# A change to a kernel

A Trainium2 kernel in raw Bass. Each change is traced through the code before it is run; then its result is given, and at the end why.

## The inputs

From the reference program:

~~~python
kernel_name = 'mk_xattn_ffn_d1_seqx_r4_5a819e'
~~~

The reference program's inputs, by name, type and shape:

~~~text
x: float32 [128, 128, 256]
ctx_1024: float32 [128, 128, 256]
L0_xattn_Wq: float32 [256, 256]
L0_xattn_bq: float32 [256]
L0_xattn_Wk: float32 [256, 256]
L0_xattn_bk: float32 [256]
L0_xattn_Wv: float32 [256, 256]
L0_xattn_bv: float32 [256]
L0_xattn_rel_emb: float32 [16, 249]
L0_ffn_gate_w: float32 [16, 256]
L0_ffn_Wg: float32 [16, 512, 256]
L0_ffn_Wu: float32 [16, 512, 256]
L0_ffn_Wd: float32 [16, 256, 512]
L0_ffn_Ws_g: float32 [512, 256]
L0_ffn_Ws_u: float32 [512, 256]
L0_ffn_Ws_d: float32 [256, 512]
~~~

## The kernel

This version passes the check below. Parts that the changes do not touch are left out, as marked.

~~~python
import concourse.bass as bass
from concourse import mybir
from contextlib import ExitStack
B, S, D = 128, 128, 256
H = 16
DK = D // H
E = 16
F = 512
CAP = S * 2 // E
P = 128
DC = D // P
FC = F // P
G = 4
GH = H // G
VW = DK + 1
# ... lines 16 to 18 left out
RELS = 2 * S - 1
# ... lines 20 to 24 left out
AX = mybir.AxisListType
def head_of(group, j):
    return (j // 2) * (H // 2) + 2 * group + j % 2
def wait(eng, sem, n):
    if not (isinstance(n, int) and n <= 0):
        eng.wait_ge(sem, n)
def count(eng, n):
    if not isinstance(n, int):
        eng.compute_val(n)
# ... lines 34 to 45 stand in the diff
    return not isinstance(b, int) or b < n
def attention_phase(nc, sem, x, ctx_in, wq, wk, wv, bq, bk, bv, rel, gate, x1_d, xn_d, lg_d):
    with ExitStack() as ctx:
        def sb(name, shape, dt=fp32):
            return ctx.enter_context(nc.sbuf_tensor(name, shape, dt))
        def pb(name, shape):
            return ctx.enter_context(nc.psum_tensor(name, shape, fp32))
        ident = sb("a_ident", [P, P])
        flip = sb("flip", [P, P])
        wq_s = sb("wq_s", [P, DC, D])
        wk_s = sb("wk_s", [P, DC, D])
        wv_s = sb("wv_s", [P, DC, D])
        gate_s = sb("gate_s", [P, DC, E])
        bq_s = sb("bq_s", [P, DC])
        bk_s = sb("bk_s", [P, DC])
        bv_row = sb("bv_row", [1, D])
        bv_all = sb("bv_all", [P, D])
        bias_in = sb("bias_in", [P, H, S])
        nbias = sb("nbias", [P, G, GH, S])
        parity = sb("parity", [P, 2])
        ppow = sb("ppow", [P, 1])
# ... lines 67 to 73 stand in the diff
        rs1 = [sb(f"rs1{s}", [P, 2]) for s in range(2)]
        xcT = [sb(f"xcT{s}", [P, 4, P]) for s in range(2)]
        qm = [sb(f"qm{s}", [P, DC, 2, P]) for s in range(2)]
        kT = [sb(f"kT{s}", [P, DC, P]) for s in range(2)]
        v1 = [sb(f"v1{s}", [P, H, VW]) for s in range(2)]
        sc = [sb(f"sc{s}", [P, G, GH, S]) for s in range(2)]
        nmax = [sb(f"nmax{s}", [P, G, GH]) for s in range(2)]
        pr = [sb(f"pr{s}", [P, G, GH, S]) for s in range(2)]
        pT = [sb(f"pT{s}", [P, G, GH, S]) for s in range(2)]
        rinv = [sb(f"rinv{s}", [P, H]) for s in range(2)]
        att = [sb(f"att{s}", [P, D]) for s in range(2)]
        x1 = [sb(f"x1{s}", [P, D]) for s in range(2)]
        st2 = [sb(f"st2{s}", [P, 6]) for s in range(2)]
        mv2 = [sb(f"mv2{s}", [P, 2]) for s in range(2)]
# ... lines 88 to 98 stand in the diff
        flip_made = sem("flip_made")
        flipped = sem("flipped")
        const_pool = sem("const_pool")
        const_dve = sem("const_dve")
        x_ld = [sem(f"x_ld{s}") for s in range(2)]
        c_ld = [sem(f"c_ld{s}") for s in range(2)]
        xb_done = sem("xb_done")
        stats1 = sem("stats1")
        var1 = sem("var1")
        eps1 = sem("eps1")
        rstd1 = sem("rstd1")
        xn_done = sem("xn_done")
        t_done = sem("t_done")
        xcT_done = sem("xcT_done")
        qk_done = sem("qk_done")
        v_done = sem("v_done")
        q_done = sem("q_done")
        kT_done = sem("kT_done")
        v1_done = sem("v1_done")
        s_done = sem("s_done")
        max_done = sem("max_done")
        exp_done = sem("exp_done")
        pt_done = sem("pt_done")
        pT_done = sem("pT_done")
        av_done = sem("av_done")
        rinv_done = sem("rinv_done")
        att_done = sem("att_done")
        x1_done = sem("x1_done")
# ... lines 127 to 130 left out
        x2_done = sem("x2_done")
        x2t_done = sem("x2t_done")
        x2T_done = sem("x2T_done")
        lgp_done = sem("lgp_done")
        lg_done = sem("lg_done")
        x1_st = [sem(f"x1_st{s}") for s in range(2)]
# ... lines 137 to 143 stand in the diff
            n_const = 0
            for dst, src in ((wq_s, wq), (wk_s, wk), (wv_s, wv)):
                sp.dma_start(dst[:, :, :], src.rearrange("(c p) n -> p c n", p=P)).then_inc(const_ld, 16)
            sp.dma_start(gate_s[:, :, :], gate.rearrange("(c p) n -> p c n", p=P)).then_inc(const_ld, 16)
            with nc.allow_non_contiguous_dma(reason="a bias vector is spread over the partitions once"):
                sp.dma_start(bq_s[:, :], bq.rearrange("(c p) -> p c", p=P)).then_inc(const_ld, 16)
                sp.dma_start(bk_s[:, :], bk.rearrange("(c p) -> p c", p=P)).then_inc(const_ld, 16)
            sp.dma_start(bv_row[:, :], bv.rearrange("(a n) -> a n", a=1)).then_inc(const_ld, 16)
            for h in range(H):
                win = bass.AP(rel.tensor, h * RELS, [[1, P], [1, S]])
                sp.dma_start(bias_in[:, h, :], win).then_inc(const_ld, 16)
# ... lines 155 to 196 stand in the diff
        @block.gpsimd
        def _(pool):
            pool.memset(ident[:, :], 0.0).then_inc(ident0, 1)
            pool.memset(flip[:, :], 0.0).then_inc(ident0, 1)
            pool.memset(parity[:, :], 0.0).then_inc(par0, 1)
            pool.memset(ppow[:, :], -0.5)
            pool.memset(epsc[:, :], EPS)
# ... lines 204 to 206 left out
            pool.affine_select(out=ident[:, :], in_=ident[:, :], compare_op=ALU.not_equal, fill=1.0,
                               base=0, pattern=[[-1, P]], channel_multiplier=1).then_inc(const_pool, 1)
            pool.wait_ge(const_ld, 16 * (7 + H))
# ... lines 210 to 249 stand in the diff
            pe.wait_ge(const_pool, 1)
            pe.wait_ge(flip_made, 1)
            for g in range(G):
                for j in range(GH):
                    last = pe.matmul(s_ps[g][:, j, :], flip[:, :], bias_in[:, head_of(g, j), :], start=True, stop=True)
# ... lines 255 to 311 stand in the diff
                if g == 0:
# ... lines 313 to 420 stand in the diff
                dve.memset(v1[s][:, :, DK:VW], 1.0).then_inc(const_dve, 1)
            dve.wait_ge(const_pool, 2)
            dve.wait_ge(par0, 1)
            blocks = ident[:, :].rearrange("p (a j d) -> p j a d", j=2, d=DK)
            for j in range(2):
                dve.tensor_reduce(parity[:, j:j + 1], blocks[:, j, :, :], AX.XY, ALU.add).then_inc(const_dve, 1)
            dve.wait_ge(const_dve, 4)
            dve.tensor_scalar(parity[:, :], parity[:, :], -float(DK) ** -0.5, None, ALU.mult).then_inc(const_dve, 1)
            dve.wait_ge(const_ld, 16 * (7 + H))
            dve.wait_ge(flipped, 1)
            for g in range(G):
                last = dve.tensor_copy(nbias[:, g, :, :], s_ps[g][:, :, :])
# ... lines 433 to 519 stand in the diff
        tot = sb("r_sum", [P, S])
        inv = sb("r_inv", [P, S])
        place = sb("r_place", [P, E, CAP], u32)
# ... lines 523 to 530 left out
        step = sem("r_step")
        exp_done = sem("r_exp_done")
# ... lines 533 to 536 left out
        def _(sp):
            sp.dma_start(raw[:, :, :], lg_d[:, :, :]).then_inc(lg_ld, 16)
        @block.gpsimd
        def _(pool):
            pool.memset(ident[:, :], 0.0).then_inc(zeroed, 1)
            pool.iota(first_row[:, :], pattern=[[0, 1]], base=0, channel_multiplier=S).then_inc(rows_made, 1)
            pool.wait_ge(zeroed, 1)
            pool.affine_select(out=ident[:, :], in_=ident[:, :], compare_op=ALU.not_equal, fill=1.0,
                               base=0, pattern=[[-1, P]], channel_multiplier=1).then_inc(ident_made, 1)
# ... lines 546 to 552 stand in the diff
            pe.wait_ge(places, 1)
            for half in range(HALF):
                last = pe.transpose(idx_ps[:, half, :], place_f[:, half * P:(half + 1) * P], ident[:, :])
# ... lines 556 to 575 stand in the diff
            dve.wait_ge(step, 5 + E)
            for e in range(E):
                dve.max_index(place[:, e, 0:8], wts[:, e, 0:8], score[:, e, :]).then_inc(step, 1)
            for e in range(E):
                dve.match_replace(rest[:, e, :], wts[:, e, 0:8], score[:, e, :], -1.0).then_inc(step, 1)
            dve.wait_ge(step, 5 + 3 * E)
            for e in range(E):
                dve.max(wts[:, e, 8:16], rest[:, e, :]).then_inc(step, 1)
            dve.wait_ge(step, 5 + 4 * E)
            for e in range(E):
                dve.max_index(place[:, e, 8:16], wts[:, e, 8:16], rest[:, e, :]).then_inc(step, 1)
            dve.wait_ge(rows_made, 1)
            dve.wait_ge(step, 5 + 5 * E)
# ... lines 589 to 591 left out
            dve.tensor_scalar(gidx[:, :], place_f[:, :], first_row_f[:, :], None, ALU.add)
            dve.wait_ge(turned, 1)
            dve.tensor_copy(idx_col[:, :, :], idx_ps[:, :, :])
def expert_phase(nc, sem, xn_rows, wg, wu, wd, gidx, wts, eo_d):
    Q = 4
    R = CAP // Q
    N = R * P
    with ExitStack() as ctx:
        def sb(name, shape, dt=fp32):
            return ctx.enter_context(nc.sbuf_tensor(name, shape, dt))
        def pb(name, shape):
            return ctx.enter_context(nc.psum_tensor(name, shape, fp32))
        ident = sb("e_ident", [P, P])
        raw = [sb(f"e_raw{k}", [P, DC * F]) for k in range(3)]
# ... lines 606 to 654 left out
        def rounds(n, s):
            return n // 2 + 1 if isinstance(n, int) else (n - s) // 2 + 1
# ... lines 657 to 665 left out
            def body(e, es, q):
                n = Q * e + q
                sp.wait_ge(ya_done, n + 1)
                sp.wait_ge(yb_done, n + 1)
                sp.dma_start(eo_d[:, e, q * R:(q + 1) * R, :], yo[q % 2][:, :, :]).then_inc(y_st[q % 2], 16)
                if q > 0 and below(e, E - 2):
                    load_weight(e + 2, q - 1)
# ... lines 673 to 676 left out
        def _(pool):
            pool.memset(ident[:, :], 0.0).then_inc(ident0, 1)
# ... lines 679 to 686 left out
            def gather(n, e, es, q):
                ready, used = count(pool, e + 1), count(pool, n - 1)
                pool.wait_ge(ident_made, 1)
                if q == 0:
                    pool.wait_ge(idx_done, ready)
                wait(pool, xt_done, used)
# ... lines 693 to 700 left out
            def body(e, es, q):
                n = Q * e + q
                if q == 1 and below(e, E - 1):
                    indices(e + 1, 1 - es)
                if q < Q - 2:
                    gather(n + 2, e, es, q + 2)
                elif below(e, E - 1):
                    gather(n + 2, e + 1, 1 - es, q + 2 - Q)
                for f in range(FC):
                    ready, used = count(pool, FC * n + f + 1), count(pool, n - 1)
                    pool.wait_ge(hhi_done, ready)
                    if f == 0:
                        wait(pool, y_done, used)
                    pool.tensor_tensor(hlo[q % 2][:, f, :], hid[f % 2][:, :], hhi[q % 2][:, f, :].bitcast(fp32),
                                       ALU.subtract).then_inc(hlo_done, 1)
# ... lines 716 to 753 left out
            def body(e, es, q):
                n = Q * e + q
                up(n, e, es, q, 0)
                if q > 0:
                    down(n - 1, es, q - 1)
                elif at_least(e, 1):
                    down(n - 1, 1 - es, Q - 1)
                up(n, e, es, q, 1)
                if below(e, E - 1) or q < Q - 1:
                    slots_T(n + 1, (q + 1) % Q)
                up(n, e, es, q, 2)
                up(n, e, es, q, 3)
# ... lines 766 to 768 left out
        def _(act):
# ... lines 770 to 773 left out
            def out_half(n, e, es, q):
# ... lines 775 to 778 left out
                for r in range(R // 2):
                    last = act.activation(yo[q % 2][:, r, :], y_ps[:, r, :], ACT.Copy,
                                          scale=w_e[es][:, q * R + r:q * R + r + 1])
# ... lines 782 to 792 left out
            def body(e, es, q):
                n = Q * e + q
                hidden(n, q, 0)
                hidden_hi(n, q, 0)
                if q > 0:
                    out_half(n - 1, e, es, q - 1)
                elif at_least(e, 1):
                    out_half(n - 1, e - 1, 1 - es, Q - 1)
                hidden(n, q, 1)
                hidden_hi(n, q, 1)
                if below(e, E - 1) or q < Q - 1:
                    slots_hi(n + 1, (q + 1) % Q)
                hidden(n, q, 2)
                hidden_hi(n, q, 2)
                hidden(n, q, 3)
                hidden_hi(n, q, 3)
# ... lines 809 to 844 left out
            def body(e, es, q):
                n = Q * e + q
                product(n, q, 0)
                if q > 0:
                    out_half(n - 1, e, es, q - 1)
                elif at_least(e, 1):
                    out_half(n - 1, e - 1, 1 - es, Q - 1)
                product(n, q, 1)
                if below(e, E - 1) or q < Q - 1:
                    slots_lo(n + 1, (q + 1) % Q)
                product(n, q, 2)
                product(n, q, 3)
                if below(e, E - 1):
                    if q == 0:
                        shares(e + 1, 1 - es)
                    else:
                        weight_parts(e + 1, 1 - es, q - 1)
            steps(dve, body)
            out_half(E * Q - 1, E - 1, 1, Q - 1)
def shared_phase(nc, sem, xn_d, x1_d, sg, su, sd, idx_col, eo_d, out):
    Q = 4
# ... lines 866 to 868 left out
    with ExitStack() as ctx:
        def sb(name, shape, dt=fp32):
            return ctx.enter_context(nc.sbuf_tensor(name, shape, dt))
        def pb(name, shape):
            return ctx.enter_context(nc.psum_tensor(name, shape, fp32))
        ident = sb("s_ident", [P, P])
        tok_i = sb("s_tok_i", [P, S], u32)
        tok = sb("s_tok", [P, S])
        raw = [sb(f"s_raw{k}", [P, DC * F]) for k in range(3)]
# ... lines 878 to 901 left out
        x_ld = [sem(f"s_x_ld{s}") for s in range(2)]
# ... lines 903 to 925 left out
        def rounds(n, s):
            return n // 2 + 1 if isinstance(n, int) else (n - s) // 2 + 1
        eo_v = eo_d.rearrange("b (h e) r d -> (e r) h b d", h=HALF)
        @block.sync
        def _(sp):
            def load(n, s):
                rows = bass.ds(n * Q, Q)
# ... lines 933 to 944 left out
            def body(n, s):
                sp.wait_ge(o_done, n + 1)
                sp.dma_start(out[bass.ds(n * Q, Q)].rearrange("b t d -> t b d"), yo[s][:, :, :]).then_inc(o_st[s], 16)
                if below(n, STEPS - 2):
                    load(n + 2, s)
# ... lines 950 to 953 left out
        def _(pool):
# ... lines 955 to 959 left out
            def body(n, s):
                for f in range(FC):
                    ready, used = count(pool, FC * n + f + 1), count(pool, n - 1)
                    pool.wait_ge(hhi_done, ready)
                    if f == 0:
                        wait(pool, y_done, used)
                    pool.tensor_tensor(hlo[s][:, f, :], hid[f % 2][:, :], hhi[s][:, f, :].bitcast(fp32),
                                       ALU.subtract).then_inc(hlo_done, 1)
            steps(pool, body)
        @block.tensor
        def _(pe):
            pe.wait_ge(ident_made, 1)
            def tokens_T(n, s):
                pe.wait_ge(x_ld[s], 16 * rounds(n, s))
# ... lines 974 to 991 left out
            def down(n, s):
                pe.wait_ge(hlo_done, FC * (n + 1))
                pe.wait_ge(eo_ld[s], 16 * HALF * rounds(n, s))
# ... lines 995 to 1008 left out
            def body(n, s):
                up(n, s, 0)
                if at_least(n, 1):
                    down(n - 1, 1 - s)
                up(n, s, 1)
                if below(n, STEPS - 1):
                    tokens_T(n + 1, 1 - s)
                up(n, s, 2)
                up(n, s, 3)
# ... lines 1018 to 1020 left out
        def _(act):
            def tokens_hi(n, s):
                act.wait_ge(xt_done, n + 1)
                wait(act, gu_done, FC * (n - 1))
                act.activation(xhi[s][:, :, :], x_ps[:, :, :], ACT.Copy).then_inc(xhi_done, 1)
# ... lines 1026 to 1029 left out
            def hidden_hi(n, s, f):
# ... lines 1031 to 1033 left out
                act.activation(hhi[s][:, f, :], hid[f % 2][:, :], ACT.Copy).then_inc(hhi_done, 1)
            tokens_hi(0, 0)
            def body(n, s):
                hidden(n, s, 0)
                hidden_hi(n, s, 0)
                hidden(n, s, 1)
                hidden_hi(n, s, 1)
                if below(n, STEPS - 1):
                    tokens_hi(n + 1, 1 - s)
                hidden(n, s, 2)
                hidden_hi(n, s, 2)
                hidden(n, s, 3)
                hidden_hi(n, s, 3)
            steps(act, body)
        @block.vector
        def _(dve):
            for k in range(3):
                dve.wait_ge(w_ld[k], 16)
                dve.tensor_copy(whi[k][:, :], raw[k][:, :]).then_inc(whi_done, 1)
                dve.wait_ge(whi_done, k + 1)
                dve.tensor_tensor(wlo[k][:, :], raw[k][:, :], whi[k][:, :].bitcast(fp32),
                                  ALU.subtract).then_inc(wlo_done, 1)
# ... lines 1056 to 1058 left out
            def tokens_lo(n, s):
                dve.wait_ge(xhi_done, n + 1)
                wait(dve, gu_done, FC * (n - 1))
                dve.tensor_tensor(xlo[s][:, :, :], x_ps[:, :, :], xhi[s][:, :, :].bitcast(fp32),
                                  ALU.subtract).then_inc(xlo_done, 1)
            def one_hot(n, s):
                wait(dve, y_done, n - 1)
                for half in range(HALF):
                    last = dve.tensor_tensor(
                        hot[s][:, half, :, :], tok[:, :].rearrange("p (o t) -> p o t", o=1).to_broadcast([P, Q, S]),
                        idx_col[:, half, bass.ds(n * Q, Q)].rearrange("p (b o) -> p b o", o=1)
                        .to_broadcast([P, Q, S]), ALU.is_equal)
                last.then_inc(hot_done, 1)
            def product(n, s, f):
                dve.wait_ge(gelu_done, FC * n + f + 1)
                wait(dve, hlo_done, FC * n + f - 1)
                dve.tensor_tensor(hid[f % 2][:, :], u_ps[f % 2][:, :], act_g[f % 2][:, :],
                                  ALU.mult).then_inc(hid_done, 1)
            def finish(n, s):
                dve.wait_ge(y_done, n + 1)
                dve.wait_ge(r_ld[s], 16 * rounds(n, s))
                if at_least(n, 2):
                    dve.wait_ge(o_st[s], 16 * (rounds(n, s) - 1))
                dve.tensor_tensor(yo[s][:, :, :], y_ps[:, :, :], res[s][:, :, :], ALU.add).then_inc(o_done, 1)
            tokens_lo(0, 0)
            def body(n, s):
                product(n, s, 0)
                if at_least(n, 1):
                    finish(n - 1, 1 - s)
                product(n, s, 1)
                if below(n, STEPS - 1):
                    tokens_lo(n + 1, 1 - s)
                product(n, s, 2)
                one_hot(n, s)
                product(n, s, 3)
            steps(dve, body)
            finish(STEPS - 1, 1)
# ... lines 1096 to 1102 stand in the diff
            return ctx.enter_context(nc.semaphore(name))
        attention_phase(nc, sem, x, ctx_in, wq, wk, wv, bq, bk, bv, rel, gate, x1_d, xn_d, lg_d)
        gidx = ctx.enter_context(nc.sbuf_tensor("gidx", [P, E * CAP], u32))
        wts = ctx.enter_context(nc.sbuf_tensor("wts", [P, E, CAP], fp32))
        idx_col = ctx.enter_context(nc.sbuf_tensor("idx_col", [P, E * CAP // P, B], fp32))
        routing_phase(nc, sem, lg_d, gidx, wts, idx_col)
        expert_phase(nc, sem, xn_d.rearrange("b t d -> (b t) d"), wg, wu, wd, gidx, wts, eo_d)
        shared_phase(nc, sem, xn_d, x1_d, sg, su, sd, idx_col, eo_d, out)
# ... lines 1111 to 1113 left out
def kernel(**inputs):
# ... lines 1115 to 1122 left out
    at = [j + n_rel if j < 0 else min(j, n_rel - 1) for j in range(MAXLEN - S, MAXLEN - S + RELS)]
    laid["L0_xattn_rel_emb"] = np.ascontiguousarray(rel[:, at[::-1]])
    nc = bacc.Bacc("TRN2", target_bir_lowering=False, num_devices=1)
    args = [nc.dram_tensor(f"in_{n}", laid[n].shape, mybir.dt.from_np(laid[n].dtype), kind="ExternalInput").ap()
            for n in _INS]
    out = nc.dram_tensor("out_0", (B, S, D), fp32, kind="ExternalOutput").ap()
# ... lines 1129 to 1131 left out
~~~

## The check

Each version is built for the chip and then run in the instruction-level simulator with its race detector on. The run must end, and the outputs must be finite and agree with the reference within bounds. A version can fail by a data race, a semaphore race, a deadlock, NaN or inf, wrong values, a read of memory that it has not written, or a refusal by the build. The simulator fills memory that was never written with NaN and refuses most reads of bytes that still belong to an earlier tile. The race detector takes semaphore waits and drains, with what follows from them, as order. Queue order serves between TensorE's matmuls and transposes, except in the row-tile case below; on another engine it does not order a compute instruction's write after an earlier compute instruction's read, whatever the distance. It also counts as data races, when nothing orders them, two engines on one PSUM bank and 32-partition quadrant, reads included; two matmuls from different row tiles of one tiling mode into one bank and quadrant; and two Pool instructions in which different Q7 cores both read or both write the same 16 partitions, the cores being counted from each operand's start partition. A wait on an engine's compute instruction covers its earlier compute instructions. Most reads of SBUF or PSUM bytes last written under another tensor's name are refused, padding included.

## Change 1, to the kernel above

~~~diff
--- before.py
+++ after.py
@@ -34,12 +34,12 @@
     return n
 def batches(eng, body):
     for b in range(4):
-        body(b, b % 2)
-    with eng.Fori(2, B // 2 - 1) as i:
-        for s in range(2):
-            body(2 * i + s, s)
-    for b in range(B - 2, B):
-        body(b, b % 2)
+        body(b, b)
+    with eng.Fori(1, B // 4 - 1) as i:
+        for s in range(4):
+            body(4 * i + s, s)
+    for b in range(B - 4, B):
+        body(b, b % 4)
 def at_least(b, n):
     return not isinstance(b, int) or b >= n
 def below(b, n):
@@ -67,7 +67,7 @@
         epsc = sb("epsc", [P, 1])
         xt = [sb(f"xt{s}", [P, D]) for s in range(2)]
         ct = [sb(f"ct{s}", [P, D]) for s in range(2)]
-        xb = [sb(f"xb{s}", [P, D]) for s in range(2)]
+        xb = [sb(f"xb{s}", [P, D]) for s in range(4)]
         xn = [sb(f"xn{s}", [P, D]) for s in range(2)]
         st1 = [sb(f"st1{s}", [P, 6]) for s in range(2)]
         mv1 = [sb(f"mv1{s}", [P, 2]) for s in range(2)]
@@ -88,11 +88,13 @@
         rs2 = [sb(f"rs2{s}", [P, 2]) for s in range(2)]
         x2 = [sb(f"x2{s}", [P, D]) for s in range(2)]
         x2T = [sb(f"x2T{s}", [P, DC, P]) for s in range(2)]
-        lg = [sb(f"lg{s}", [E, S]) for s in range(2)]
+        lg = [sb(f"lg{s}", [P, E]) for s in range(2)]
         s_ps = [pb(f"s_ps{g}", [P, GH, S]) for g in range(G)]
         front = pb("front", [P, 4, P])
-        ring = [pb("ringA", [P, 4, P]), pb("ringB", [P, 4, P])]
-        o_ps = pb("o_ps", [P, H, VW])
+        ring = [pb(f"ring{k}", [P, 4, P]) for k in range(2)]
+        o_ps = pb("o_ps", [P, H * VW + E])
+        o_heads = o_ps[:, 0:H * VW].rearrange("p (h d) -> p h d", d=VW)
+        o_logits = o_ps[:, H * VW:H * VW + E]
         const_ld = sem("const_ld")
         ident0 = sem("ident0")
         par0 = sem("par0")
@@ -137,7 +139,7 @@
         x2_st = [sem(f"x2_st{s}") for s in range(2)]
         lg_st = [sem(f"lg_st{s}") for s in range(2)]
         def rounds(b, s):
-            return b // 2 + 1 if isinstance(b, int) else (b - s) // 2 + 1
+            return b // 2 + 1 if isinstance(b, int) else (b - s % 2) // 2 + 1
         block = ctx.enter_context(nc.Block())
         @block.sync
         def _(sp):
@@ -155,42 +157,37 @@
             def load_x(b, s):
                 wait(sp, xn_done, b - 1)
                 wait(sp, xb_done, b - 1)
-                sp.dma_start(xt[s][:, :], x[b]).then_inc(x_ld[s], 16)
+                sp.dma_start(xt[s % 2][:, :], x[b]).then_inc(x_ld[s % 2], 16)
             def load_ctx(b, s):
                 wait(sp, t_done, b - 1)
-                sp.dma_start(ct[s][:, :], ctx_in[b]).then_inc(c_ld[s], 16)
-            load_x(0, 0)
-            load_ctx(0, 0)
-            load_x(1, 1)
-            load_ctx(1, 1)
-            load_x(2, 0)
+                sp.dma_start(ct[s % 2][:, :], ctx_in[b]).then_inc(c_ld[s % 2], 16)
+            for b in range(2):
+                load_x(b, b)
+                load_ctx(b, b)
+            load_x(2, 2)
+            load_ctx(2, 2)
+            load_x(3, 3)
             def store_rows(b, s):
                 sp.wait_ge(x1_done, b + 1)
-                sp.dma_start(x1_d[b], x1[s][:, :]).then_inc(x1_st[s], 16)
+                sp.dma_start(x1_d[b], x1[s % 2][:, :]).then_inc(x1_st[s % 2], 16)
                 sp.wait_ge(x2_done, b + 1)
-                sp.dma_start(xn_d[b], x2[s][:, :]).then_inc(x2_st[s], 16)
+                sp.dma_start(xn_d[b], x2[s % 2][:, :]).then_inc(x2_st[s % 2], 16)
             def store_logits(b, s):
                 sp.wait_ge(lg_done, b + 1)
-                sp.dma_start(lg_d[b], lg[s][:, :]).then_inc(lg_st[s], 16)
+                sp.dma_start(lg_d[b], lg[s % 2][:, :]).then_inc(lg_st[s % 2], 16)
             def body(b, s):
+                if below(b, B - 4):
+                    load_x(b + 4, s)
                 if below(b, B - 3):
-                    load_x(b + 3, 1 - s)
-                if below(b, B - 2):
-                    load_ctx(b + 2, s)
+                    load_ctx(b + 3, s + 3)
                 if at_least(b, 1):
-                    store_rows(b - 1, 1 - s)
-                if at_least(b, 2):
-                    store_logits(b - 2, s)
-            for b in range(4):
-                body(b, b % 2)
-            with sp.Fori(2, B // 2 - 2) as i:
-                for s in range(2):
-                    body(2 * i + s, s)
-            for b in range(B - 4, B):
-                body(b, b % 2)
-            store_rows(B - 1, 1)
-            store_logits(B - 2, 0)
-            store_logits(B - 1, 1)
+                    store_rows(b - 1, s - 1)
+                if at_least(b, 3):
+                    store_logits(b - 3, s - 3)
+            batches(sp, body)
+            store_rows(B - 1, 3)
+            for b in range(B - 3, B):
+                store_logits(b, b % 4)
             for s in range(2):
                 for done in (x1_st[s], x2_st[s], lg_st[s]):
                     sp.wait_ge(done, 16 * B // 2)
@@ -210,40 +207,42 @@
             pool.partition_broadcast(bv_all[:, :], bv_row[0:1, :], channels=P).then_inc(const_pool, 1)
             pool.wait_ge(const_pool, 2)
             def keep_residual(b, s):
-                pool.wait_ge(x_ld[s], 16 * rounds(b, s))
-                wait(pool, x1_done, b - 1)
-                pool.tensor_tensor(xb[s][:, :], xt[s][:, :], bv_all[:, :], ALU.add).then_inc(xb_done, 1)
+                pool.wait_ge(x_ld[s % 2], 16 * rounds(b, s))
+                wait(pool, x1_done, b - 3)
+                pool.tensor_tensor(xb[s % 4][:, :], xt[s % 2][:, :], bv_all[:, :], ALU.add).then_inc(xb_done, 1)
             def inverse_root(b, s, stats, mv, rs, eps, rstd):
                 pool.wait_ge(stats, b + 1)
-                pool.tensor_tensor(rs[s][:, 1:2], mv[s][:, 1:2], epsc[:, :], ALU.add).then_inc(eps, 1)
+                pool.tensor_tensor(rs[s % 2][:, 1:2], mv[s % 2][:, 1:2], epsc[:, :], ALU.add).then_inc(eps, 1)
                 pool.wait_ge(eps, b + 1)
-                pool.tensor_tensor(rs[s][:, 0:1], rs[s][:, 1:2], ppow[:, :], ALU.pow).then_inc(rstd, 1)
-            keep_residual(0, 0)
-            inverse_root(0, 0, stats1, mv1, rs1, eps1, rstd1)
-            keep_residual(1, 1)
-            inverse_root(1, 1, stats1, mv1, rs1, eps1, rstd1)
+                pool.tensor_tensor(rs[s % 2][:, 0:1], rs[s % 2][:, 1:2], ppow[:, :], ALU.pow).then_inc(rstd, 1)
+            for b in range(3):
+                keep_residual(b, b)
+                inverse_root(b, b, stats1, mv1, rs1, eps1, rstd1)
+            def residual(b, s):
+                pool.wait_ge(att_done, b + 1)
+                if at_least(b, 2):
+                    pool.wait_ge(x1_st[s % 2], 16 * (rounds(b, s) - 1))
+                pool.tensor_tensor(x1[s % 2][:, :], att[s % 2][:, :], xb[s % 4][:, :], ALU.add).then_inc(x1_done, 1)
             def second_norm(b, s):
                 inverse_root(b, s, stats2, mv2, rs2, eps2, rstd2)
                 ready, used, stored = count(pool, b + 1), count(pool, b - 1), count(pool, 16 * (rounds(b, s) - 1))
                 pool.wait_ge(const_pool, 2)
                 pool.wait_ge(rstd2, ready)
                 wait(pool, x2t_done, used)
-                wait(pool, x2_st[s], stored)
-                pool.tensor_scalar(x2[s][:, :], x1[s][:, :], mv2[s][:, 0:1], rs2[s][:, 0:1],
+                wait(pool, x2_st[s % 2], stored)
+                pool.tensor_scalar(x2[s % 2][:, :], x1[s % 2][:, :], mv2[s % 2][:, 0:1], rs2[s % 2][:, 0:1],
                                    ALU.subtract, ALU.mult).then_inc(x2_done, 1)
             def body(b, s):
                 if at_least(b, 1):
-                    second_norm(b - 1, 1 - s)
-                if below(b, B - 2):
-                    inverse_root(b + 2, s, stats1, mv1, rs1, eps1, rstd1)
-                pool.wait_ge(att_done, b + 1)
-                if at_least(b, 2):
-                    pool.wait_ge(x1_st[s], 16 * (rounds(b, s) - 1))
-                pool.tensor_tensor(x1[s][:, :], att[s][:, :], xb[s][:, :], ALU.add).then_inc(x1_done, 1)
-                if below(b, B - 2):
-                    keep_residual(b + 2, s)
+                    residual(b - 1, s - 1)
+                if below(b, B - 3):
+                    keep_residual(b + 3, s + 3)
+                    inverse_root(b + 3, s + 3, stats1, mv1, rs1, eps1, rstd1)
+                if at_least(b, 1):
+                    second_norm(b - 1, s - 1)
             batches(pool, body)
-            second_norm(B - 1, 1)
+            residual(B - 1, 3)
+            second_norm(B - 1, 3)
         @block.tensor
         def _(pe):
             pe.wait_ge(const_ld, 16 * (7 + H))
@@ -255,57 +254,52 @@
             last.then_inc(flipped, 1)
             def transposes(b, s):
                 pe.wait_ge(xn_done, b + 1)
-                pe.wait_ge(c_ld[s], 16 * rounds(b, s))
-                wait(pe, q_done, 4 * b)
-                wait(pe, kT_done, b)
+                pe.wait_ge(c_ld[s % 2], 16 * rounds(b, s))
+                wait(pe, v1_done, b - 1)
+                wait(pe, x2T_done, b - 4)
                 for c in range(DC):
-                    pe.transpose(front[:, c, :], xn[s][:, c * P:(c + 1) * P], ident[:, :])
+                    pe.transpose(front[:, c, :], xn[s % 2][:, c * P:(c + 1) * P], ident[:, :])
                 for c in range(DC):
-                    last = pe.transpose(front[:, DC + c, :], ct[s][:, c * P:(c + 1) * P], ident[:, :])
+                    last = pe.transpose(front[:, DC + c, :], ct[s % 2][:, c * P:(c + 1) * P], ident[:, :])
                 last.then_inc(t_done, 1)
             def project_qk(b, s):
                 pe.wait_ge(xcT_done, b + 1)
                 for w, o in ((wq_s, 0), (wk_s, DC)):
                     for m in range(DC):
                         for c in range(DC):
-                            last = pe.matmul(front[:, o + m, :], w[:, c, m * P:(m + 1) * P], xcT[s][:, o + c, :],
-                                             start=c == 0, stop=c == DC - 1)
+                            last = pe.matmul(front[:, o + m, :], w[:, c, m * P:(m + 1) * P],
+                                             xcT[s % 2][:, o + c, :], start=c == 0, stop=c == DC - 1)
                 last.then_inc(qk_done, 1)
             def project_v(b, s):
-                wait(pe, lg_done, b - 2)
-                wait(pe, pT_done, 4 * b - 5)
-                out = ring[1][:, 0:2, :].rearrange("p a n -> p (a n)")
+                pe.wait_ge(xcT_done, b + 1)
+                wait(pe, kT_done, b + 2 if below(b, B - 1) else B)
+                out = front[:, 0:DC, :].rearrange("p a n -> p (a n)")
                 for c in range(DC):
-                    last = pe.matmul(out, xcT[s][:, DC + c, :], wv_s[:, c, :], start=c == 0, stop=c == DC - 1)
+                    last = pe.matmul(out, xcT[s % 2][:, DC + c, :], wv_s[:, c, :], start=c == 0, stop=c == DC - 1)
                 last.then_inc(v_done, 1)
-            def scores(b, s):
-                if isinstance(b, int) and b == 0:
-                    pe.wait_ge(const_dve, 6)
-                wait(pe, max_done, H * b)
-                pe.wait_ge(q_done, 4 * (b + 1))
-                pe.wait_ge(kT_done, b + 1)
+            def rows_T(b, s):
+                pe.wait_ge(x2_done, b + 1)
+                for c in range(DC):
+                    last = pe.transpose(front[:, DC + c, :], x2[s % 2][:, c * P:(c + 1) * P], ident[:, :])
+                last.then_inc(x2t_done, 1)
+            def scores(b, s, pair):
+                wait(pe, max_done, H * (b - 1) + 2 * GH * (pair + 1))
+                if pair == 0:
+                    if isinstance(b, int) and b == 0:
+                        pe.wait_ge(const_dve, 6)
+                    pe.wait_ge(q_done, 4 * (b + 1))
+                    pe.wait_ge(kT_done, b + 1)
                 for j in range(GH):
-                    for g in range(G):
+                    for g in (2 * pair, 2 * pair + 1):
                         rows = slice(32 * g, 32 * g + 32)
-                        last = pe.matmul(s_ps[g][:, j, :], qm[s][rows, j // 2, j % 2, :], kT[s][rows, j // 2, :],
-                                         start=True, stop=True)
+                        last = pe.matmul(s_ps[g][:, j, :], qm[s % 2][rows, j // 2, j % 2, :],
+                                         kT[s % 2][rows, j // 2, :], start=True, stop=True)
                 last.then_inc(s_done, 1)
             def probs_T(b, s, g):
                 pe.wait_ge(exp_done, H * b + GH * (g + 1))
-                if g == 1:
-                    pe.wait_ge(pT_done, 4 * b + 1)
-                elif g == 2:
-                    if below(b, B - 1):
-                        pe.wait_ge(v1_done, b + 2)
-                    if at_least(b, 3):
-                        pe.wait_ge(x2T_done, b - 2)
-                elif g == 3:
-                    pe.wait_ge(pT_done, 4 * b + 2)
-                else:
-                    wait(pe, pT_done, 4 * b)
-                bank = ring[1] if g == 2 else ring[0]
+                wait(pe, pT_done, 4 * b + g - 1)
                 for j in range(GH):
-                    last = pe.transpose(bank[:, j, :], pr[s][:, g, j, :], ident[:, :])
+                    last = pe.transpose(ring[g % 2][:, j, :], pr[s % 2][:, g, j, :], ident[:, :])
                 last.then_inc(pt_done, 1)
             def weigh_values(b, s, g):
                 pe.wait_ge(pT_done, 4 * b + g + 1)
@@ -313,108 +307,112 @@
                     pe.wait_ge(v1_done, b + 1)
                     wait(pe, att_done, b)
                 for j in range(GH):
-                    last = pe.matmul(o_ps[:, head_of(g, j), :], pT[s][:, g, j, :], v1[s][:, head_of(g, j), :],
-                                     start=True, stop=True)
+                    last = pe.matmul(o_heads[:, head_of(g, j), :], pT[s % 2][:, g, j, :],
+                                     v1[s % 2][:, head_of(g, j), :], start=True, stop=True)
                 if g == G - 1:
                     last.then_inc(av_done, 1)
-            def rows_T(b, s):
-                pe.wait_ge(x2_done, b + 1)
-                pe.wait_ge(pT_done, 4 * b + 7 if not isinstance(b, int) or b < B - 1 else 4 * B)
-                for c in range(DC):
-                    last = pe.transpose(ring[1][:, c, :], x2[s][:, c * P:(c + 1) * P], ident[:, :])
-                last.then_inc(x2t_done, 1)
             def logits(b, s):
                 pe.wait_ge(x2T_done, b + 1)
                 for c in range(DC):
-                    last = pe.matmul(ring[1][0:E, 2, :], gate_s[:, c, :], x2T[s][:, c, :],
-                                     start=c == 0, stop=c == DC - 1)
+                    last = pe.matmul(o_logits, x2T[s % 2][:, c, :], gate_s[:, c, :], start=c == 0, stop=c == DC - 1)
                 last.then_inc(lgp_done, 1)
             transposes(0, 0)
             project_qk(0, 0)
-            project_v(0, 0)
-            scores(0, 0)
+            pe.wait_ge(kT_done, 1)
+            out = front[:, 0:DC, :].rearrange("p a n -> p (a n)")
+            for c in range(DC):
+                last = pe.matmul(out, xcT[0][:, DC + c, :], wv_s[:, c, :], start=c == 0, stop=c == DC - 1)
+            last.then_inc(v_done, 1)
+            scores(0, 0, 0)
+            scores(0, 0, 1)
+            pe.wait_ge(v1_done, 1)
+            transposes(1, 1)
+            project_qk(1, 1)
             def body(b, s):
+                if at_least(b, 1):
+                    weigh_values(b - 1, s - 1, G - 1)
+                if below(b, B - 2):
+                    pe.wait_ge(kT_done, b + 2)
+                    transposes(b + 2, s + 2)
                 if below(b, B - 1):
-                    transposes(b + 1, 1 - s)
-                if at_least(b, 2):
-                    logits(b - 2, s)
+                    scores(b + 1, s + 1, 0)
                 probs_T(b, s, 0)
-                if below(b, B - 1):
-                    project_qk(b + 1, 1 - s)
-                    project_v(b + 1, 1 - s)
+                if below(b, B - 2):
+                    project_qk(b + 2, s + 2)
                 probs_T(b, s, 1)
                 weigh_values(b, s, 0)
                 probs_T(b, s, 2)
                 weigh_values(b, s, 1)
+                if below(b, B - 1):
+                    project_v(b + 1, s + 1)
+                if at_least(b, 2):
+                    rows_T(b - 2, s - 2)
+                if below(b, B - 1):
+                    scores(b + 1, s + 1, 1)
                 probs_T(b, s, 3)
-                if below(b, B - 1):
-                    scores(b + 1, 1 - s)
                 weigh_values(b, s, 2)
-                weigh_values(b, s, 3)
-                if at_least(b, 1):
-                    rows_T(b - 1, 1 - s)
+                if at_least(b, 2):
+                    logits(b - 2, s - 2)
             batches(pe, body)
-            logits(B - 2, 0)
-            pe.wait_ge(lg_done, B - 1)
-            rows_T(B - 1, 1)
-            logits(B - 1, 1)
+            weigh_values(B - 1, 3, G - 1)
+            for b in range(B - 2, B):
+                pe.wait_ge(x2T_done, b)
+                rows_T(b, b % 4)
+                pe.wait_ge(att_done, B)
+                pe.wait_ge(lg_done, b)
+                logits(b, b % 4)
         @block.scalar
         def _(act):
             def front_T(b, s):
                 act.wait_ge(t_done, b + 1)
                 wait(act, v_done, b - 1)
-                act.activation(xcT[s][:, :, :], front[:, :, :], ACT.Copy).then_inc(xcT_done, 1)
+                act.activation(xcT[s % 2][:, :, :], front[:, :, :], ACT.Copy).then_inc(xcT_done, 1)
             def keys(b, s):
                 act.wait_ge(q_done, 4 * (b + 1))
-                wait(act, s_done, b - 1)
+                wait(act, s_done, 2 * (b - 1))
                 for c in range(DC):
-                    last = act.activation(kT[s][:, c, :], front[:, DC + c, :], ACT.Identity, bias=bk_s[:, c:c + 1])
+                    last = act.activation(kT[s % 2][:, c, :], front[:, DC + c, :], ACT.Identity,
+                                          bias=bk_s[:, c:c + 1])
                 last.then_inc(kT_done, 1)
             def values(b, s):
                 act.wait_ge(v_done, b + 1)
                 wait(act, av_done, b - 1)
-                act.activation(v1[s][:, :, 0:DK],
-                               ring[1][:, 0:2, :].rearrange("p a (h d) -> p (a h) d", d=DK),
+                act.activation(v1[s % 2][:, :, 0:DK],
+                               front[:, 0:DC, :].rearrange("p a (h d) -> p (a h) d", d=DK),
                                ACT.Copy).then_inc(v1_done, 1)
+            def rows(b, s):
+                act.wait_ge(x2t_done, b + 1)
+                wait(act, lgp_done, b - 1)
+                act.activation(x2T[s % 2][:, :, :], front[:, DC:2 * DC, :], ACT.Copy).then_inc(x2T_done, 1)
             def exps(b, s, g):
                 wait(act, pt_done, 4 * (b - 2) + g + 1)
                 for j in range(GH):
                     act.wait_ge(max_done, H * b + GH * g + j + 1)
-                    act.activation(pr[s][:, g, j, :], sc[s][:, g, j, :], ACT.Exp,
-                                   bias=nmax[s][:, g, j:j + 1], scale=-1.0).then_inc(exp_done, 1)
-            def rows(b, s):
-                act.wait_ge(x2t_done, b + 1)
-                wait(act, lgp_done, b - 1)
-                act.activation(x2T[s][:, :, :], ring[1][:, 0:DC, :], ACT.Copy).then_inc(x2T_done, 1)
-            def logits(b, s):
-                act.wait_ge(lgp_done, b + 1)
-                if at_least(b, 2):
-                    act.wait_ge(lg_st[s], 16 * (rounds(b, s) - 1))
-                act.activation(lg[s][:, :], ring[1][0:E, 2, :], ACT.Copy).then_inc(lg_done, 1)
+                    act.activation(pr[s % 2][:, g, j, :], sc[s % 2][:, g, j, :], ACT.Exp,
+                                   bias=nmax[s % 2][:, g, j:j + 1], scale=-1.0).then_inc(exp_done, 1)
             front_T(0, 0)
             act.wait_ge(const_ld, 16 * (7 + H))
             keys(0, 0)
             act.wait_ge(const_dve, 3)
             values(0, 0)
+            front_T(1, 1)
+            keys(1, 1)
             def body(b, s):
-                if below(b, B - 1):
-                    front_T(b + 1, 1 - s)
-                if at_least(b, 2):
-                    logits(b - 2, s)
                 exps(b, s, 0)
-                if below(b, B - 1):
-                    keys(b + 1, 1 - s)
+                if below(b, B - 2):
+                    front_T(b + 2, s + 2)
                 exps(b, s, 1)
-                if below(b, B - 1):
-                    values(b + 1, 1 - s)
+                if below(b, B - 2):
+                    keys(b + 2, s + 2)
                 exps(b, s, 2)
                 exps(b, s, 3)
-                if at_least(b, 1):
-                    rows(b - 1, 1 - s)
+                if below(b, B - 1):
+                    values(b + 1, s + 1)
+                if at_least(b, 2):
+                    rows(b - 2, s - 2)
             batches(act, body)
-            logits(B - 2, 0)
-            rows(B - 1, 1)
-            logits(B - 1, 1)
+            rows(B - 2, 2)
+            rows(B - 1, 3)
         @block.vector
         def _(dve):
             for s in range(2):
@@ -433,87 +431,100 @@
             last.then_inc(const_dve, 1)
             dve.wait_ge(const_dve, 6)
             def stats(src, b, s, st, mv, var, done):
-                dve.bn_stats(st[s][:, :], src[s][:, :]).then_inc(var, 1)
+                dve.bn_stats(st[s % 2][:, :], src[s % 2][:, :]).then_inc(var, 1)
                 ready = count(dve, b + 1)
                 dve.wait_ge(const_dve, 6)
                 dve.wait_ge(var, ready)
-                dve.bn_aggr(mv[s][:, :], st[s][:, :]).then_inc(done, 1)
+                dve.bn_aggr(mv[s % 2][:, :], st[s % 2][:, :]).then_inc(done, 1)
             def stats_in(b, s):
-                dve.wait_ge(x_ld[s], 16 * rounds(b, s))
+                dve.wait_ge(x_ld[s % 2], 16 * rounds(b, s))
                 wait(dve, rstd1, b - 1)
                 stats(xt, b, s, st1, mv1, var1, stats1)
             def norm_in(b, s):
                 dve.wait_ge(rstd1, b + 1)
                 wait(dve, t_done, b - 1)
-                dve.tensor_scalar(xn[s][:, :], xt[s][:, :], mv1[s][:, 0:1], rs1[s][:, 0:1],
+                dve.tensor_scalar(xn[s % 2][:, :], xt[s % 2][:, :], mv1[s % 2][:, 0:1], rs1[s % 2][:, 0:1],
                                   ALU.subtract, ALU.mult).then_inc(xn_done, 1)
             def queries(b, s):
                 dve.wait_ge(qk_done, b + 1)
-                wait(dve, s_done, b - 1)
+                wait(dve, s_done, 2 * (b - 1))
                 for c in range(DC):
                     for j in range(2):
-                        dve.tensor_scalar(qm[s][:, c, j, :], front[:, c, :], bq_s[:, c:c + 1], parity[:, j:j + 1],
+                        dve.tensor_scalar(qm[s % 2][:, c, j, :], front[:, c, :], bq_s[:, c:c + 1], parity[:, j:j + 1],
                                           ALU.add, ALU.mult).then_inc(q_done, 1)
             def add_bias_and_max(b, s, g):
-                ready, used = count(dve, b + 1), count(dve, H * (b - 2) + GH * (g + 1))
+                ready, used = count(dve, 2 * b + g // 2 + 1), count(dve, H * (b - 2) + GH * (g + 1))
                 dve.wait_ge(const_dve, 6)
-                if g == 0:
-                    dve.wait_ge(s_done, ready)
+                dve.wait_ge(s_done, ready)
                 wait(dve, exp_done, used)
                 for j in range(GH):
-                    dve.tensor_tensor_reduce(out=sc[s][:, g, j, :], in0=s_ps[g][:, j, :], in1=nbias[:, g, j, :],
+                    dve.tensor_tensor_reduce(out=sc[s % 2][:, g, j, :], in0=s_ps[g][:, j, :], in1=nbias[:, g, j, :],
                                              scale=1.0, scalar=-LOWEST, op0=ALU.add, op1=ALU.min,
-                                             accum_out=nmax[s][:, g, j:j + 1]).then_inc(max_done, 1)
+                                             accum_out=nmax[s % 2][:, g, j:j + 1]).then_inc(max_done, 1)
             def probs_out(b, s, g):
                 dve.wait_ge(pt_done, 4 * b + g + 1)
                 if g == 0:
                     wait(dve, av_done, b - 1)
-                bank = ring[1] if g == 2 else ring[0]
-                dve.tensor_copy(pT[s][:, g, :, :], bank[:, :, :]).then_inc(pT_done, 1)
+                dve.tensor_copy(pT[s % 2][:, g, :, :], ring[g % 2][:, :, :]).then_inc(pT_done, 1)
             def normalise(b, s):
                 dve.wait_ge(av_done, b + 1)
                 wait(dve, x1_done, b - 1)
-                dve.reciprocal(rinv[s][:, :], o_ps[:, :, DK]).then_inc(rinv_done, 1)
+                dve.reciprocal(rinv[s % 2][:, :], o_heads[:, :, DK]).then_inc(rinv_done, 1)
+                if at_least(b, 2):
+                    logits_out(b - 2, s - 2)
                 dve.wait_ge(rinv_done, b + 1)
-                dve.tensor_tensor(att[s][:, :].rearrange("p (h d) -> p h d", d=DK), o_ps[:, :, 0:DK],
-                                  rinv[s][:, :].rearrange("p (h o) -> p h o", o=1).to_broadcast([P, H, DK]),
+                dve.tensor_tensor(att[s % 2][:, :].rearrange("p (h d) -> p h d", d=DK), o_heads[:, :, 0:DK],
+                                  rinv[s % 2][:, :].rearrange("p (h o) -> p h o", o=1).to_broadcast([P, H, DK]),
                                   ALU.mult).then_inc(att_done, 1)
+            def logits_out(b, s):
+                dve.wait_ge(lgp_done, b + 1)
+                if at_least(b, 2):
+                    dve.wait_ge(lg_st[s % 2], 16 * (rounds(b, s) - 1))
+                dve.tensor_copy(lg[s % 2][:, :], o_logits).then_inc(lg_done, 1)
             def stats_out(b, s):
                 dve.wait_ge(x1_done, b + 1)
                 wait(dve, x2_done, b - 1)
                 stats(x1, b, s, st2, mv2, var2, stats2)
-            for b in range(2):
+            for b in range(3):
                 stats_in(b, b)
                 norm_in(b, b)
-            queries(0, 0)
+                if b < 2:
+                    queries(b, b)
             def body(b, s):
                 add_bias_and_max(b, s, 0)
                 if at_least(b, 1):
-                    stats_out(b - 1, 1 - s)
+                    probs_out(b - 1, s - 1, 3)
                 add_bias_and_max(b, s, 1)
+                if at_least(b, 1):
+                    normalise(b - 1, s - 1)
                 add_bias_and_max(b, s, 2)
                 probs_out(b, s, 0)
                 add_bias_and_max(b, s, 3)
-                if below(b, B - 1):
-                    queries(b + 1, 1 - s)
+                if below(b, B - 2):
+                    queries(b + 2, s + 2)
+                if below(b, B - 3):
+                    stats_in(b + 3, s + 3)
                 probs_out(b, s, 1)
-                if below(b, B - 2):
-                    stats_in(b + 2, s)
+                if at_least(b, 1):
+                    stats_out(b - 1, s - 1)
                 probs_out(b, s, 2)
-                if below(b, B - 2):
-                    norm_in(b + 2, s)
-                probs_out(b, s, 3)
-                normalise(b, s)
+                if below(b, B - 3):
+                    norm_in(b + 3, s + 3)
             batches(dve, body)
-            stats_out(B - 1, 1)
+            probs_out(B - 1, 3, 3)
+            normalise(B - 1, 3)
+            stats_out(B - 1, 3)
+            logits_out(B - 2, 2)
+            logits_out(B - 1, 3)
 def routing_phase(nc, sem, lg_d, gidx, wts, idx_col):
     HALF = E * CAP // P
     with ExitStack() as ctx:
         def sb(name, shape, dt=fp32):
             return ctx.enter_context(nc.sbuf_tensor(name, shape, dt))
         ident = sb("r_ident", [P, P])
-        raw = sb("r_raw", [P, E, S])
-        ex = sb("r_exp", [P, E, S])
+        raw = sb("r_raw", [P, S, E])
+        less = sb("r_less", [P, S, E])
+        ex = sb("r_exp", [P, S, E])
         score = sb("r_score", [P, E, S])
         rest = sb("r_rest", [P, E, S])
         top = sb("r_max", [P, S])
@@ -546,7 +557,7 @@
         @block.scalar
         def _(act):
             act.wait_ge(step, 2)
-            act.activation(ex[:, :, :], rest[:, :, :], ACT.Exp).then_inc(exp_done, 1)
+            act.activation(ex[:, :, :], less[:, :, :], ACT.Exp).then_inc(exp_done, 1)
         @block.tensor
         def _(pe):
             pe.wait_ge(ident_made, 1)
@@ -556,20 +567,19 @@
             last.then_inc(turned, 1)
         @block.vector
         def _(dve):
-            def over_experts(t):
-                return t[:, :, :].rearrange("p e t -> p t e")
             def per_token(t):
-                return t[:, :].rearrange("p (o t) -> p o t", o=1).to_broadcast([P, E, S])
+                return t[:, :].rearrange("p (t o) -> p t o", o=1).to_broadcast([P, S, E])
             dve.wait_ge(lg_ld, 16)
-            dve.tensor_reduce(top[:, :], over_experts(raw), AX.X, ALU.max).then_inc(step, 1)
+            dve.tensor_reduce(top[:, :], raw[:, :, :], AX.X, ALU.max).then_inc(step, 1)
             dve.wait_ge(step, 1)
-            dve.tensor_tensor(rest[:, :, :], raw[:, :, :], per_token(top), ALU.subtract).then_inc(step, 1)
+            dve.tensor_tensor(less[:, :, :], raw[:, :, :], per_token(top), ALU.subtract).then_inc(step, 1)
             dve.wait_ge(exp_done, 1)
-            dve.tensor_reduce(tot[:, :], over_experts(ex), AX.X, ALU.add).then_inc(step, 1)
+            dve.tensor_reduce(tot[:, :], ex[:, :, :], AX.X, ALU.add).then_inc(step, 1)
             dve.wait_ge(step, 3)
             dve.reciprocal(inv[:, :], tot[:, :]).then_inc(step, 1)
             dve.wait_ge(step, 4)
-            dve.tensor_tensor(score[:, :, :], ex[:, :, :], per_token(inv), ALU.mult).then_inc(step, 1)
+            dve.tensor_tensor(score[:, :, :].rearrange("p e t -> p t e"), ex[:, :, :], per_token(inv),
+                              ALU.mult).then_inc(step, 1)
             dve.wait_ge(step, 5)
             for e in range(E):
                 dve.max(wts[:, e, 0:8], score[:, e, :]).then_inc(step, 1)
@@ -1096,7 +1106,7 @@
 def program(nc, x, ctx_in, wq, bq, wk, bk, wv, bv, rel, gate, wg, wu, wd, sg, su, sd, out):
     x1_d = nc.dram_tensor("x1_rows", [B, S, D], fp32).ap()
     xn_d = nc.dram_tensor("normed_rows", [B, S, D], fp32).ap()
-    lg_d = nc.dram_tensor("router_logits", [B, E, S], fp32).ap()
+    lg_d = nc.dram_tensor("router_logits", [B, S, E], fp32).ap()
     eo_d = nc.dram_tensor("expert_outputs", [B, E, CAP, D], fp32).ap()
     with ExitStack() as ctx:
         def sem(name):
~~~

### Trace

1. Hunks in order.
- `batches`: four slots per loop; `Fori(1, 31)` covers b=4..123, with 0..3 and 124..127 unrolled.
- Buffers: `xb` four slots; `lg` becomes [P, E]; `o_ps` becomes [P, 288] with `o_heads` and `o_logits`.
- `rounds` uses `s % 2`.
- SP: `load_x` four ahead, `load_ctx` three ahead, `store_logits` three behind.
- Pool: residual(b-1), then first norm of b+3, then second norm of b-1.
- PE: `project_v` and `rows_T` move into `front`, `logits` into `o_ps`, scores split in pairs.
- ACT: `values` and `rows` read `front`; the logits copy moves to DVE.
- DVE: reordered, with `logits_out` inside `normalise`.
- Routing: [S, E] layout, new `less`; `lg_d` is [B, S, E].

2. Loop indices. In the loop b is at most 123, so `load_x(b + 4, s)` reaches 127. Negative slots go through `% 2` or `% 4`. For b=4i-1 with s=-1, `rounds` gives (4i-2)//2+1 = 2i, the right count. For normalise(3) inside the loop, `logits_out(1)` waits for 16*(1-1)=0, which holds at once. These indices hold.

3. PSUM space. `s_ps` takes 4 banks, `front` 1, `ring` 2, and `o_ps` 288*4=1152 bytes in 1 bank: 8 in all. Each matmul output stays in one bank. The routing tensors grow by one [P, S, E], 8 KiB, far from the limit.

4. `o_ps`, shared by value heads, logits and two readers. Can PE write while DVE reads?
- PE order: weigh(b,0) after `wait(pe, att_done, b)`, weigh(b,1), weigh(b,2), logits(b-2), then weigh(b,3) in body(b+1), which raises `av_done` to b+1.
- DVE normalise(b) waits for `av_done` b+1, and its reciprocal, `logits_out(b-2)` and `att` product all precede `att_done` b+1.
- The next PE write is weigh(b+1,0), after `att_done` b+1.
- A `start=True` clears bits across the bank, but the two logits matmuls run back to back and every head is a single matmul, so no open group is disturbed.
- In the tail, `pe.wait_ge(att_done, B)` and `pe.wait_ge(lg_done, b)` precede each logits.
This bank is closed.

5. Slot reuse elsewhere.
- xcT: front_T(b+2) waits for `v_done` b+1, so project_v(b) is done.
- kT: keys(b+2) waits for `s_done` 2(b+1), so scores(b,1) is done.
- v1: values(b+1) waits for `av_done` b, so weigh(b-1,3) is done.
- xb: keep_residual(b+3) uses slot (b-1)%4 after `x1_done` b.
- x1: residual(b-1) overwrites what second_norm(b-3) read; second_norm(b-2) waited on `rstd2`, b-1, an increment queued behind that read on Pool.
All are ordered.

6. Deadlock. At trip b, transposes(b+2) needs `xn_done` b+3 (DVE body b-1), `kT_done` b+2 and `v1_done` b+1 (ACT body b-1). scores(b+1,0) needs max(b,0..1), which DVE does before normalise. project_qk(b+2) needs front_T(b+2), which follows only exps(b,0). project_v(b+1) needs keys(b+2), which follows queries(b+2). Pool's `residual(b-1)` precedes both DVE's `stats_out` and `norm_in` needs. Prologue: queries(1) needs project_qk(1), which needs values(0). No cycle appears.

7. The `front` bank, in PE order at trip b: transposes(b+2), project_qk(b+2), project_v(b+1), rows_T(b-2).
- Before transposes(b+2): `v1_done` b+1 covers values(b); `wait(pe, x2T_done, b - 4)` called with b+2 gives b-2, covering rows(b-3); `kT_done` b+2 covers keys(b+1), which itself waited for the queries.
- front_T(b+2) reads after `t_done` b+3; project_qk waits for `xcT_done` b+3.
- queries(b+2) on DVE wait for `qk_done`; keys(b+2) on ACT wait for all four `q_done`, so those readers do not meet.
- project_v(b+1) waits for `kT_done` b+3.
Up to there the bank is handed over cleanly. What remains is the pair after project_v.

8. Does anything separate values(b+1) from rows_T(b-2)? The printed lines:
- PE: `last.then_inc(v_done, 1)` ends project_v(b+1); rows_T(b-2) then has only `pe.wait_ge(x2_done, b + 1)`, and writes `front[:, DC + c, :]`.
- ACT: values has `act.wait_ge(v_done, b + 1)` and `wait(act, av_done, b - 1)`, and reads `front[:, 0:DC, :]`.
Take b=2. PE issues project_v(3), raising `v_done` to 4, then rows_T(0), which needs `x2_done` 1. That comes from Pool's second_norm(0) in its body(1), possibly long before. ACT's values(3) needs `v_done` 4 and `av_done` 2; both can hold while rows_T(0) runs. Columns differ (0..1 against 2..3), but both lie in the one 2 KiB bank, on all 128 partitions.

9. Could an indirect order close it?
- rows_T before values would need values to wait for `x2t_done` or a later PE event. On ACT the instructions before values(3) are exps(2,*), on `max_done` up to 16*2+16=48 and `pt_done` of batch 0. max(2,3) needs `s_done` 6, from scores(2,1) in PE body(1), before rows_T(0). The `x2t_done` wait stands in `rows`, behind values.
- values before rows_T would need a wait for `v1_done` 4 or a later ACT event ahead of rows_T on PE, or behind `x2_done` 1. The `v1_done` waits ahead of it at trip 2 reach only 3, and second_norm(0) depends on nothing of batch 3.
Neither direction holds. The Trainium skill's PSUM page says a TensorE write and a ScalarE read on one bank and quadrant collide even at disjoint columns, with no stall or arbitration, and the check counts this as a data race. It recurs for b=2..126.

10. Remaining places.
- `ring[g % 2]`: probs_T(b,g) waits for `pT_done` 4b+g-1, the copy two groups back, so it is closed.
- `s_ps` pairs wait for H(b-1)+8(pair+1) maxima, which covers both banks of the pair.
- Routing: `less` is written by DVE before step 2 and read by ACT after `act.wait_ge(step, 2)`; `score` is written in full through its "p t e" view before step 5.
No further fault there.

11. Weighing. No build refusal, missing first write or wait cycle was found. The one fault is the unordered pair values(b+1) on ACT and rows_T(b-2) on PE in the `front` bank, first at b=2 in the attention phase, ahead of routing. The missing order holds on every schedule, so the detector should report a PSUM bank conflict.

Verdict before the run: it fails with a data race (chance of passing: 6 in 100).

### Result

The version failed with a data race.

~~~text
PsumBankConflict: PSUM bank conflict (core 0): Activation READ(front) and the earlier PE WRITE(front) both use PSUM bank 4, partitions 0-31, and nothing orders them: the earlier instruction is PE instruction #226 and engine Activation is only synchronized with PE instructions through #224.
Prior Instruction I-887 :  PE Matmult out=[dt.float32@front_set+384:[[512, 128], [1, 128]]] in=[dt.float32@a_ident_set:[[128, 128], [1, 128]], dt.float32@x20_set+128:[[256, 128], [1, 128]]] start_tensor_calc=True stop_tensor_calc=True is_transpose=True tile_size=(128, 128) tile_position=(0, 0)  update:S[x2t_done]++1
Current Instruction I-1995 : ACT Activation wait:S[av_done]>=2 out=[dt.float32@v11_set:[[272, 128], [17, 16], [1, 16]]] in=[dt.float32@front_set:[[512, 128], [1, 256]], 0, 1, 0] func=ActivationFunctionType.Copy  update:S[v1_done]++1
~~~

## Trying a fix

Steps 8 and 9 found it. The message's Activation, waiting for `av_done` 2 and writing `v11`, is values(3). PE #226, reading `x20` and raising `x2t_done`, is rows_T(0). Activation knows PE only through #224. rows_T(b) must wait for `v1_done` b+4, capped at B.

~~~diff
--- before.py
+++ after.py
@@ -280,4 +280,5 @@
             def rows_T(b, s):
                 pe.wait_ge(x2_done, b + 1)
+                wait(pe, v1_done, b + 4 if below(b, B - 4) else B)
                 for c in range(DC):
                     last = pe.transpose(front[:, DC + c, :], x2[s % 2][:, c * P:(c + 1) * P], ident[:, :])
~~~

At trip b, rows_T(b-2) now waits for values(b+1). That needs project_v(b+1), already issued, `av_done` b, and exps(b,3), whose scores came a trip earlier, so no cycle appears. The cap covers rows_T(125) to rows_T(127). In trips 126 and 127, where transposes are absent, the `exp_done` waits in `probs_T` cover the earlier reads of `front`. The main risk is a second fault hidden behind the first. Chance of passing: 88 in 100.

The patched version passed the check.

The run confirms that the added wait closes the reported conflict and that no second fault stops the check; it was not run on a chip. It cures the fault and gives up an overlap: `rows_T`, and the scores queued behind it on PE, now stand behind `values(b + 1)` and the exps ahead of it. The cause's "must wait" is too strong, since order in the other direction would serve too. No other place needs mending.

## Why change 1 failed

The deciding rule is the check's: two engines unordered on one PSUM bank and quadrant, reads included. Before the change both results used `ring[1]`, and `probs_T(b, s, 2)` waited for `v1_done` b + 2 ahead of that trip's `rows_T`. The Trainium skill's PSUM page supports the rule for silicon: disjoint columns still collide, an error is raised and readers mostly get wrong data. A chip would be harmed whenever the two overlap; not run.

The trace in hindsight. Steps 8 and 9 decided it, naming the pair, the trip and the bank.

Step 9 has two false phrases. The first is "On ACT the instructions before values(3) are exps(2,*)". In trip 2 `front_T(4)` and `keys(4)` also stand before it. Their waits are `t_done` 5, `v_done` 3, `q_done` 20 and `s_done` 6, all met from PE work issued ahead of `rows_T(0)`, so the conclusion stands. The second is "second_norm(0) depends on nothing of batch 3": on Pool it is queued behind `inverse_root` of batches 3 and 4, and `stats_in(4)` follows `queries(3)` on DVE. None of these needs `values(3)`, so that conclusion stands too.

The counts 48, 6, 4 and 2, and the range b=2..126, recount correctly. The patched version passes with one added wait, which supports the closures of steps 4 to 7 and 10 under the check.

To carry over. When a change moves two PE results into one PSUM bank and 32-partition quadrant, check that each engine reading the first is ordered, in either direction, against the PE write issued after it, even at disjoint columns; the producer's semaphore alone orders only one side.
